# A change to a kernel

A Trainium2 kernel in raw Bass. Each change is traced through the code before it is run; then its result is given, and at the end why.

## The inputs

From the reference program:

~~~python
kernel_name = 'mk_gnn_preln_d1_gnn_r8_3109e3'
_drawn_inputs = setup_inputs
def setup_inputs(seed: int=0):
    np.random.seed(seed)
    _w = jnp.asarray
    def _rec_inputs():
        import jax
        import jax.numpy as jnp
        _gk = jax.random.key(seed)
        x = -0.0003713 + 1 * jax.random.normal(jax.random.fold_in(_gk, 1), (6250, 256), jnp.float32)
        _s = jax.random.randint(jax.random.fold_in(_gk, 2), (100000,), 0, 6250, jnp.int32)
        _d = jax.random.randint(jax.random.fold_in(_gk, 3), (100000,), 0, 6250, jnp.int32)
        _loop = jnp.arange(6250, dtype=jnp.int32)
        src = jnp.concatenate([_s, _d, _loop])
        dst = jnp.concatenate([_d, _s, _loop])
        _o = jnp.argsort(dst, stable=True)
        src = src[_o]
        dst = dst[_o]
        edge_attr_65 = 0.000166551 + 1.00014 * jax.random.normal(jax.random.fold_in(_gk, 11), (206250, 65), jnp.float32)
        return (x, src, dst, edge_attr_65)
    x, src, dst, edge_attr_65 = _rec_inputs()
    def _L0_gnn_setup():
        import jax, jax.numpy as jnp
        import numpy as np
        N_NODES = 6250
        N_EDGES = 100000
        D = 256
        F_EDGE = 64
        LN_EPS = 1e-05
        key = jax.random.key(seed)
        ks = jax.random.split(key, 12)
        s = 0.05
        return {'x': jax.random.normal(ks[0], (N_NODES, D), jnp.float32), 'edge_index': jax.random.randint(ks[1], (2, N_EDGES), 0, N_NODES, jnp.int64), 'edge_attr': jax.random.normal(ks[2], (N_EDGES, F_EDGE + 1), jnp.float32), 'W_e1': jax.random.normal(ks[3], (D, F_EDGE), jnp.float32) * s, 'b_e1': jnp.zeros((D,), jnp.float32), 'W_e2': jax.random.normal(ks[4], (D, D), jnp.float32) * s, 'b_e2': jnp.zeros((D,), jnp.float32), 'W_le': jax.random.normal(ks[5], (D, D), jnp.float32) * s, 'b_le': jnp.zeros((D,), jnp.float32), 'W_g1': jax.random.normal(ks[6], (D, D), jnp.float32) * s, 'b_g1': jnp.zeros((D,), jnp.float32), 'ln_g': jnp.ones((D,), jnp.float32), 'ln_b': jnp.zeros((D,), jnp.float32), 'W_g2': jax.random.normal(ks[7], (D, D), jnp.float32) * s, 'b_g2': jnp.zeros((D,), jnp.float32)}
    _L0_gnn_all = _L0_gnn_setup()
    _L0_gnn_in = {k: v for k, v in _L0_gnn_all.items() if k in ('W_e1', 'b_e1', 'W_e2', 'b_e2', 'W_le', 'b_le', 'W_g1', 'b_g1', 'ln_g', 'ln_b', 'W_g2', 'b_g2')}
    del _L0_gnn_all
    return {'x': x, 'src': src, 'dst': dst, 'edge_attr_65': edge_attr_65, 'L0_gnn_W_e1': _L0_gnn_in['W_e1'], 'L0_gnn_b_e1': _L0_gnn_in['b_e1'], 'L0_gnn_W_e2': _L0_gnn_in['W_e2'], 'L0_gnn_b_e2': _L0_gnn_in['b_e2'], 'L0_gnn_W_le': _L0_gnn_in['W_le'], 'L0_gnn_b_le': _L0_gnn_in['b_le'], 'L0_gnn_W_g1': _L0_gnn_in['W_g1'], 'L0_gnn_b_g1': _L0_gnn_in['b_g1'], 'L0_gnn_ln_g': _L0_gnn_in['ln_g'], 'L0_gnn_ln_b': _L0_gnn_in['ln_b'], 'L0_gnn_W_g2': _L0_gnn_in['W_g2'], 'L0_gnn_b_g2': _L0_gnn_in['b_g2']}
def setup_inputs(seed=0):
    import zlib
    import numpy as np
    out = dict(_drawn_inputs(seed))
    spreads = {'L0_gnn_b_e1': (0.0, 2.0),
     'L0_gnn_b_e2': (0.0, 0.445),
     'L0_gnn_b_le': (0.0, 0.1),
     'L0_gnn_b_g1': (0.0, 2.0),
     'L0_gnn_ln_g': (1.0, 0.2),
     'L0_gnn_ln_b': (0.0, 0.1),
     'L0_gnn_b_g2': (0.0, 0.1)}
    factors = {'edge_attr_65': 4.079, 'L0_gnn_W_e1': 4.893}
    for name, (base, spread) in spreads.items():
        noise = np.random.default_rng([zlib.crc32(name.encode()), seed]).standard_normal(out[name].shape)
        drawn = base * np.exp(spread * noise) if base else spread * noise
        out[name] = jnp.asarray(drawn.astype(out[name].dtype))
    for name, factor in factors.items():
        out[name] = (out[name] * factor).astype(out[name].dtype)
    return out
~~~

## The kernel

This version passes the check below. Parts that the changes do not touch are left out, as marked.

~~~python
import concourse.bass as bass
from concourse import mybir
from contextlib import ExitStack
F32 = mybir.dt.float32
F32R = mybir.dt.float32r
I32 = mybir.dt.int32
ALU = mybir.AluOpType
ACT = mybir.ActivationFunctionType
AX = mybir.AxisListType
N = 6250
E = 206250
D = 256
F = 64
EPS = 1e-05
P = 128
NT = 49
NP = NT * P
LAST = N - (NT - 1) * P
ST = 125
NS = E // ST
TILES = (E + P - 1) // P
FULL = E // P
TAIL = E - FULL * P
UNITS = TILES // 4
GU = 7
GROUPS = (UNITS + GU - 1) // GU
GE = GU * 4 * P
TOP = NP - P
NR = 3
NX = 4
NW = 1
NM = 4
FUSE = 7
SPLIT = 9
EDGES = 1
LATE = 8
FIRST = 8
ASIDE = 4
COUNT = 12
OWN = 9
HOLD = 2
NXT = 3
TILE_AFTER = {g: 6 * ((g - 3) // GU) + (g - 3) % GU for g in range(3, GROUPS) if (g - 3) % GU < GU - 1}
NEED = 8
NODE_GROUPS = [(4 * g, min(4, NT - 4 * g)) for g in range((NT + 3) // 4)]
def gnn(nc, x, src, dst, src_m, dst_m, pol_m, pol, first, attrT, W_e1T, b_e1, b_e1r, W_e2, b_e2, W_leT, b_le,
        W_g1T, b_g1, ln_g, ln_b, W_g2T, b_g2, out):
    ctx = ExitStack()
    with ctx:
        tables = nc.dram_tensor("gather_table", [NP, D], F32, kind="Internal").ap()
        aggd = nc.dram_tensor("aggregate_table", [NP + P, D], F32, kind="Internal").ap()
        def sb(name, shape, dt=F32, c=ctx):
            return c.enter_context(nc.sbuf_tensor(name, shape, dt))
        def sem(name, c=ctx):
            return c.enter_context(nc.semaphore(name))
        bank = [ctx.enter_context(nc.psum_tensor(f"bank{i}", [P, 512], F32)) for i in range(8)]
# ... lines 57 to 59 left out
        aggT = sb("aggT", [P, 2, NP])
# ... lines 61 to 64 left out
        g1r = sb("g1r", [P, D], F32R)
        g2r = sb("g2r", [P, D], F32R)
        onr = sb("onr", [P, P], F32R)
# ... lines 68 to 77 left out
        ble = sb("ble", [P, D])
        lng = sb("lng", [P, 2])
        lnb = sb("lnb", [P, 2])
        wg1 = sb("wg1", [P, 2, D])
        wg2 = sb("wg2", [P, 2, D])
# ... lines 83 to 85 left out
        def setup(c):
            we2 = sb("we2", [P, 2, D], F32, c)
            wle = sb("wle", [P, 2, D], F32, c)
            btmp = sb("btmp", [P, D], F32, c)
# ... lines 90 to 100 left out
            s_w = sem("s_w", c)
            s_i = sem("s_i", c)
# ... lines 103 to 127 left out
            def weights(eng):
                for dst_ap, src_ap in loads:
                    eng.dma_start(dst_ap, src_ap).then_inc(s_w, 16)
            def indices(eng):
                eng.wait_ge(s_z, 3)
                for dst_ap, src_ap in edges:
                    eng.dma_start(dst_ap, src_ap).then_inc(s_i, 16)
            def gpsimd(eng):
                eng.memset(dst_i[:, FULL:TILES], 2 * NP).then_inc(s_z, 1)
                eng.memset(sidx[:, FULL:TILES], 0).then_inc(s_z, 1)
                eng.memset(gt[:, FULL:TILES], 0.0).then_inc(s_z, 1)
                eng.memset(ones[:, :], 1.0).then_inc(s_m, 1)
                eng.memset(onr[:, :].bitcast(F32), 1.0).then_inc(s_m, 1)
                eng.memset(c2r[:, :].bitcast(F32), 0.0).then_inc(s_m, 1)
                eng.memset(g1r[:, :].bitcast(F32), 0.0).then_inc(s_m, 1)
                eng.memset(g2r[:, :].bitcast(F32), 0.0).then_inc(s_m, 1)
                eng.memset(w1r[:, 1, :].bitcast(F32), 0.0).then_inc(s_m, 1)
                eng.iota(iota_i[:, :], pattern=[[1, P]], base=0, channel_multiplier=0).then_inc(s_io, 1)
# ... lines 146 to 149 left out
            def fuse(eng):
                eng.wait_ge(s_w, 16 * len(loads))
                for k in range(2):
                    for m in range(2):
                        eng.matmul(bank[0][:, D * k:D * k + D], we2[:, m, P * k:P * k + P], wle[:, m, :],
                                   start=(m == 0), stop=(m == 1))
                for m in range(2):
                    last = eng.matmul(bank[1][:, 0:D], be2[:, m:m + 1].broadcast_to([P, P]), wle[:, m, :],
                                      start=(m == 0), stop=(m == 1))
                last.then_inc(s_c, 1)
            def count_bad(eng):
                eng.wait_ge(s_bad, 1)
                eng.wait_ge(s_m, 6)
                eng.matmul(bank[6][0:1, D:D + 1], bad[:, 0:1], ones[:, 0:1], start=True, stop=True).then_inc(s_f, 1)
            n = [0]
            def link(eng, ins):
                n[0] += 1
                ins.then_inc(s_v, 1)
                eng.wait_ge(s_v, n[0])
            def vector(eng):
                eng.wait_ge(s_io, 2)
                eng.tensor_copy(iota[:, :], iota_i[:, :])
                yield
                eng.wait_ge(s_w, 16 * len(loads))
                eng.wait_ge(s_m, 6)
                eng.tensor_copy(w1r[0:F, 0, :], w1[0:F, :])
# ... lines 176 to 180 left out
                eng.tensor_tensor(w1r[32:33, 1, :], btmp[32:33, :], btmr[32:33, :].bitcast(F32),
                                  ALU.subtract).then_inc(s_wt, 1)
                yield
                eng.wait_ge(s_c, 1)
# ... lines 185 to 190 left out
                eng.tensor_tensor(wcr[:, 1, :, :], wc[:, :, :], wcr[:, 0, :, :].bitcast(F32),
                                  ALU.subtract).then_inc(s_wt, 1)
                yield
            def slots_and_gates(eng):
                w = 4 * GU
                m = FULL // w
                sv = slot[:, 0:m * w].rearrange("p (g k) -> p g k", k=w)
                bv = base[:, 0:m].rearrange("p (g k) -> p g k", k=1).broadcast_to([P, m, w])
                eng.wait_ge(s_i, 16 * len(edges))
                eng.tensor_copy(base[:, :], first_i[:, :])
                link(eng, eng.tensor_copy(slot[:, :], dst_i[:, :]))
# ... lines 202 to 211 left out
                yield
            def aside(eng):
                eng.memset(low2[:, :], 0.0)
                eng.tensor_copy(need[:, 3:GROUPS], need_i[:, :, :].rearrange("p a b -> p (a b)")[:, 0:GROUPS - 3])
                yield
                link(eng, eng.tensor_copy(g1r[0:1, :], bg1[:, :]))
                eng.tensor_tensor(g1r[32:33, :], bg1[:, :], g1r[0:1, :].bitcast(F32), ALU.subtract)
                yield
                link(eng, eng.tensor_copy(g2r[0:1, :], bg2[:, :]))
                eng.tensor_tensor(g2r[32:33, :], bg2[:, :], g2r[0:1, :].bitcast(F32), ALU.subtract).then_inc(s_gb, 1)
                yield
                eng.tensor_reduce(low2[:, 0:1], slot[:, 0:FULL], axis=AX.X, op=ALU.max)
# ... lines 224 to 229 left out
                eng.tensor_copy(low2[0:TAIL, 2:3], slot[0:TAIL, FULL:TILES])
                link(eng, eng.tensor_copy(low2[0:TAIL, 3:4], slot[0:TAIL, FULL:TILES]))
                yield
                link(eng, eng.tensor_scalar(low2[:, 0:4:2], low2[:, 0:4:2], 0.0, None, ALU.is_gt))
                eng.tensor_scalar(low2[:, 4:5], low2[:, 4:5], 0.0, None, ALU.is_lt)
                link(eng, eng.tensor_scalar(low2[:, 1:4:2], low2[:, 1:4:2], float(1 - P), None, ALU.is_lt))
                eng.tensor_reduce(bad[:, 0:1], low2[:, :], axis=AX.X, op=ALU.max).then_inc(s_bad, 1)
                yield
            def flag(eng):
                eng.wait_ge(s_f, 1)
                eng.tensor_copy(flag_i[:, :], bank[6][0:1, D:D + 1]).then_inc(s_fl, 1)
            return {"weights": weights, "indices": indices, "gpsimd": gpsimd, "fuse": fuse, "count_bad": count_bad,
                    "vector": vector, "edges": slots_and_gates, "aside": aside, "flag": flag, "s_i": s_i, "n_i": 16 * len(edges), "s_w": s_w,
                    "n_w": 16 * len(loads)}
        s_x = [sem(f"s_x{i}") for i in range(len(NODE_GROUPS))]
        def nodes(c, tag, s_o1, s_o, again, cx):
            h = sb(f"h{tag}", [P, 2, 4, D], F32, c)
            nb = sb(f"nb{tag}", [P, NT], F32, c)
            x_sb = sb(f"x_sb{tag}", [P, NT, D], F32, cx)
            G = len(NODE_GROUPS)
            s_z = sem(f"s_z{tag}", c)
            s_bl = sem(f"s_bl{tag}", c)
            s_st = sem(f"s_st{tag}", c)
            s_ag = sem(f"s_ag{tag}", c)
            s_sq = sem(f"s_sq{tag}", c)
# ... lines 255 to 261 left out
            def loads(eng):
                for g, (t, n) in enumerate(NODE_GROUPS[:-1]):
                    eng.dma_start(x_sb[:, t:t + n, :],
                                  x[t * P:(t + n) * P, :].rearrange("(t p) d -> p t d", p=P)).then_inc(s_x[g], 16)
                    if g == 0:
                        eng.dma_start(ble[:, :], b_le[None, :].broadcast_to([P, D])).then_inc(s_bl, 16)
                eng.wait_ge(s_z, 1)
                eng.dma_start(x_sb[0:LAST, NT - 1, :], x[(NT - 1) * P:N, :]).then_inc(s_x[-1], 16)
            def stores(eng):
                for g, (t, n) in enumerate(NODE_GROUPS):
                    eng.wait_ge(s_hb, g + 1)
                    eng.dma_start(tables[t * P:(t + n) * P, :].rearrange("(t p) d -> p t d", p=P),
                                  x_sb[:, t:t + n, :]).then_inc(s_o1 if g < FIRST else s_o, 16)
                    yield g
            def vector(eng):
                eng.memset(x_sb[96:P, NT - 1, :], 0.0).then_inc(s_z, 1)
                def finish_group(g):
                    t, n = NODE_GROUPS[g]
                    eng.wait_ge(s_sq, g + 1)
                    eng.reciprocal(rs[:, t:t + n], rs[:, t:t + n]).then_inc(s_rs, 1)
                    eng.wait_ge(s_rs, g + 1)
                    eng.scalar_tensor_tensor(out=nb[:, t:t + n], in0=mv[:, t:t + n, 0], scalar=-1.0,
                                             in1=rs[:, t:t + n], op0=ALU.mult, op1=ALU.mult).then_inc(s_n, 1)
# ... lines 285 to 301 left out
                def evacuate(g):
                    t, n = NODE_GROUPS[g]
                    eng.wait_ge(s_t, g + 1)
                    for k in range(2):
                        last = eng.copy(aggT[:, k, t * P:(t + n) * P], bank[4 + 2 * (g % 2) + k][:, 0:n * P])
                    last.then_inc(s_e, 1)
                eng.wait_ge(s_id, 3)
                def root(g):
                    t, n = NODE_GROUPS[g]
                    eng.wait_ge(s_ag, g + 1)
                    eng.activation(rs[:, t:t + n], mv[:, t:t + n, 1], ACT.Sqrt, bias=eps[:, 0:1]).then_inc(s_sq, 1)
# ... lines 313 to 344 left out
            def tensor(eng):
                eng.wait_ge(s_id, 3)
                for g, (t, n) in enumerate(NODE_GROUPS):
                    eng.wait_ge(s_h, g + 1)
                    if g >= 2:
                        eng.wait_ge(s_e, g - 1)
                    for j in range(n):
                        for k in range(2):
                            last = eng.transpose(bank[4 + 2 * (g % 2) + k][:, j * P:j * P + P],
                                                 h[:, g % 2, j, k * P:k * P + P], ident[:, :])
                    last.then_inc(s_t, 1)
                    yield g
# ... lines 357 to 360 left out
        s_wg = sem("s_wg")
        s_wt = sem("s_wt")
        s_sl = sem("s_sl")
        s_gb = sem("s_gb")
# ... lines 365 to 375 left out
        def part(u):
            return raw[:, (u // 2) % NR, 512 * (u % 2):512 * (u % 2) + 512]
        def loaded(eng, u):
            eng.wait_ge(r_load[(u // 2) % NR], 32 * ((u // 2) // NR + 1))
        def load_raw(eng, n):
            w = min(1024, E - 1024 * n)
            for r in (0, F):
                eng.dma_start(raw[r:r + F, n % NR, 0:w], attrT[1:1 + F, 1024 * n:1024 * n + w]).then_inc(r_load[n % NR], 16)
        def raw_high(eng, u):
            loaded(eng, u)
            if u >= NM:
                eng.wait_ge(r_l1, 2 * (u - NM) + 2)
            eng.copy(rhi[:, u % NM, :], part(u)).then_inc(r_rh, 1)
        def raw_low(eng, u):
            loaded(eng, u)
            eng.wait_ge(r_rh, u + 1)
            eng.tensor_tensor(rlo[F:P, u % NM, :], part(u)[F:P], rhi[F:P, u % NM, :].bitcast(F32),
                              ALU.subtract).then_inc(r_rl, 1)
        def nodes_again():
            with ExitStack() as c:
# ... lines 396 to 399 left out
                def _(eng):
                    eng.wait_ge(n_o, 16 * NT)
                    b["loads"](eng)
                    for _ in b["stores"](eng):
                        pass
                    eng.wait_ge(s_ob, 16 * len(NODE_GROUPS))
                @block.scalar
                def _(eng):
                    for _ in b["scalar"](eng):
                        pass
                @block.gpsimd
                def _(eng):
                    for _ in b["gpsimd"](eng):
                        pass
                @block.tensor
                def _(eng):
                    for _ in b["tensor"](eng):
                        pass
                @block.vector
                def _(eng):
                    eng.wait_ge(n_o, 16 * NT)
                    for _ in b["vector"](eng):
                        pass
        def edge_path():
            with ExitStack() as c:
# ... lines 425 to 436 left out
                hn = sb("hn", [P, 2, D], F32, c)
                rt = sb("rt", [P, 2, 2, P], F32, c)
                hx = sb("hx", [P, NX, 4, D], F32, c)
                away = b["h"][:, 1, :, :].rearrange("p (a b) (c d) -> p a (b c) d", a=2, c=2)
# ... lines 441 to 450 left out
                r_sg = sem("r_sg", c)
                r_ev = sem("r_ev", c)
                n_x = [sem(f"n_x{i}", c) for i in range(NXT)]
                n_up = sem("n_up", c)
                n_st = sem("n_st", c)
                n_ag = sem("n_ag", c)
                n_sq = sem("n_sq", c)
                n_rs = sem("n_rs", c)
                n_hn = sem("n_hn", c)
                n_tu = sem("n_tu", c)
                n_rt = sem("n_rt", c)
                n_dn = sem("n_dn", c)
                n_y = sem("n_y", c)
                r_tr = sem("r_tr", c)
                r_ad = sem("r_ad", c)
                LA = [bank[0], bank[1]]
                LB = [bank[2], bank[3], bank[4], bank[5]]
                SG = [bank[6], bank[7]]
                def after(t):
                    return min(GU * (t // 6) + t % 6 + 3, GROUPS - 1)
                def home(t):
                    return LA[0] if t == NT - 1 else SG[after(t) % 2]
                def rows(t):
                    return LAST if t == NT - 1 else P
                def seeds(u):
                    return u - 1 + u // 2
                block = c.enter_context(nc.Block())
                @block.sync
                def _(eng):
                    def x_load(t):
                        if t >= NXT:
                            eng.wait_ge(n_o, 16 * (t - NXT + 1))
                        eng.dma_start(xt[0:rows(t), t % NXT, :], x[t * P:t * P + rows(t), :]).then_inc(n_x[t % NXT], 16)
                    def store(t):
                        eng.wait_ge(n_y, t + 1)
                        eng.dma_start(out[t * P:t * P + rows(t), :], xt[0:rows(t), t % NXT, :]).then_inc(n_o, 16)
                    b["loads"](eng)
                    a["weights"](eng)
                    load_raw(eng, 0)
                    for g in b["stores"](eng):
                        if g == EDGES:
                            a["indices"](eng)
                        if g == LATE:
                            load_raw(eng, 1)
                    load_raw(eng, 2)
                    eng.dma_start(wg1[:, :, :], W_g1T.rearrange("(k p) n -> p k n", p=P)).then_inc(s_wg, 16)
                    eng.dma_start(wg2[:, :, :], W_g2T.rearrange("(k p) n -> p k n", p=P)).then_inc(s_wg, 16)
                    eng.wait_ge(s_o1, 16 * FIRST)
                    for t in range(NXT):
                        x_load(t)
                    place = {(GU * g + 23) // 2: t for g, t in TILE_AFTER.items()}
                    done = 0
                    for n in range(NR, (UNITS + 1) // 2):
                        eng.wait_ge(r_rl, 2 * (n - NR) + 2)
                        load_raw(eng, n)
                        if n in place:
                            done = place[n] + 1
                            if done >= 2:
                                x_load(done + 1)
                            store(done - 1)
                    for t in range(done, NT):
                        if t >= 1 and t + 2 < NT:
                            x_load(t + 2)
                        store(t)
                @block.gpsimd
                def _(eng):
                    a["gpsimd"](eng)
                    for _ in b["gpsimd"](eng):
                        pass
                    eng.wait_ge(a["s_i"], a["n_i"])
                    eng.wait_ge(s_o1, 16 * FIRST)
                    eng.wait_ge(s_oa, 16 * (len(NODE_GROUPS) - FIRST))
                    for u in range(UNITS):
                        if u >= NX and u % NW == 0:
# ... lines 525 to 531 left out
                def _(eng):
                    def hidden_high(u):
                        if u >= 2:
                            eng.wait_ge(r_l2, 2 * (u - 2) + 2)
                        for k in range(2):
                            eng.wait_ge(r_l1, 2 * u + k + 1)
                            eng.activation(hh[:, u % 2, k, :], LA[k][:, :], ACT.Relu).then_inc(r_hh, 1)
                    def seed(u):
                        eng.wait_ge(r_ml, 2 * (u - 2) + 2)
                        for q in range(u % 2, 2):
                            eng.copy(LB[(2 * u + q) % 4][:, :].rearrange("p (j n) -> p j n", j=2),
                                     c2[:, :].rearrange("p (a n) -> p a n", a=1).broadcast_to([P, 2, D])).then_inc(r_sd, 1)
                    def message_high(u, q):
                        if u >= 2:
                            eng.wait_ge(r_sg, u - 1)
                        eng.wait_ge(r_t, 2 * u + q + 1)
                        eng.activation(mh[:, u % 2, 2 * q:2 * q + 2, :],
                                       LB[(2 * u + q) % 4][:, :].rearrange("p (j n) -> p j n", j=2),
                                       ACT.Relu).then_inc(r_mh, 1)
                    def onehot(u):
                        if u >= 2:
                            eng.wait_ge(r_oh, u - 1)
                        for j in range(4):
                            t = 4 * u + j
                            last = eng.activation(away[:, u % 2, j, :], iota[:, :], ACT.Abs, bias=slot[:, t:t + 1])
                        last.then_inc(r_aw, 1)
                    def onehot_end(u):
                        eng.wait_ge(r_aw, u + 1)
                        if u >= 3:
                            eng.wait_ge(r_sg, u - 2)
                        eng.activation(oh[:, u % 3, :, :], away[:, u % 2, :, :], ACT.Relu, bias=1.0,
                                       scale=-1.0).then_inc(r_oh, 1)
                    def window_out(g):
                        eng.wait_ge(r_sg, min(GU * g + GU, UNITS))
                        if g >= 2:
                            eng.wait_ge(r_tr, g - 1)
                        eng.copy(agw[:, g % 2, :], SG[g % 2][:, 0:D]).then_inc(r_ev, 1)
                    def root(t):
                        eng.wait_ge(n_ag, t + 1)
                        eng.activation(rs[:, t:t + 1], mv[:, t:t + 1, 1], ACT.Sqrt, bias=eps[:, 0:1]).then_inc(n_sq, 1)
                    def lift(t):
                        eng.wait_ge(n_tu, t + 1)
                        if t == 0:
                            eng.wait_ge(a["s_w"], a["n_w"])
                        if t >= 2:
                            eng.wait_ge(n_dn, t - 1)
                        for k in range(2):
                            last = eng.activation(rt[:, t % 2, k, :], home(t)[:, D + k * P:D + k * P + P], ACT.Relu,
                                                  bias=lnb[:, k:k + 1], scale=lng[:, k:k + 1])
                        last.then_inc(n_rt, 1)
# ... lines 582 to 589 left out
                    eng.wait_ge(s_sl, 1)
                    eng.wait_ge(b["s_hb"], len(NODE_GROUPS) - 1)
                    onehot(0)
                    onehot_end(0)
                    raw_high(eng, 2)
                    eng.wait_ge(s_wt, 2)
                    for u in range(UNITS):
                        if u + 1 < UNITS:
# ... lines 598 to 623 left out
                def _(eng):
                    def hidden_low(u):
                        if u >= 2:
                            eng.wait_ge(r_l2, 2 * (u - 2) + 2)
                        for k in range(2):
                            eng.wait_ge(r_hh, 2 * u + k + 1)
                            eng.scalar_tensor_tensor(out=hl[:, u % 2, k, :], in0=LA[k][:, :], scalar=0.0,
                                                     in1=hh[:, u % 2, k, :].bitcast(F32),
                                                     op0=ALU.max, op1=ALU.subtract).then_inc(r_hl, 1)
                    def total(u, q):
                        eng.wait_ge(r_l2, 2 * u + q + 1)
                        for j in range(2):
                            t = 4 * u + 2 * q + j
                            eng.wait_ge(r_hx[t % (4 * NX)], 16 * (t // (4 * NX) + 1))
                            b = LB[(2 * u + q) % 4][:, D * j:D * j + D]
                            last = eng.scalar_tensor_tensor(out=b, in0=b, scalar=gt[:, t:t + 1],
                                                            in1=hx[:, u % NX, 2 * q + j, :],
                                                            op0=ALU.mult, op1=ALU.add)
                        last.then_inc(r_t, 1)
                    def message_low(u):
                        if u >= 2:
                            eng.wait_ge(r_sg, u - 1)
                        for q in range(2):
                            eng.wait_ge(r_mh, 2 * u + q + 1)
                            eng.scalar_tensor_tensor(out=ml[:, u % 2, 2 * q:2 * q + 2, :],
                                                     in0=LB[(2 * u + q) % 4][:, :].rearrange("p (j n) -> p j n", j=2),
                                                     scalar=0.0,
                                                     in1=mh[:, u % 2, 2 * q:2 * q + 2, :].bitcast(F32),
                                                     op0=ALU.max, op1=ALU.subtract).then_inc(r_ml, 1)
                    def window_add(g):
                        b0 = eng.value_load(base_i[0:1, g:g + 1], min_val=0, max_val=TOP)
                        eng.wait_ge(r_tr, g + 1)
                        if g == 0:
                            eng.wait_ge(b["s_e"], len(NODE_GROUPS))
                        if g >= 1:
                            eng.wait_ge(r_ad, g)
                        to = aggT[:, :, bass.ds(b0, P)]
                        eng.tensor_tensor(to, to, SG[g % 2][:, D:D + 2 * P].rearrange("p (k n) -> p k n", k=2),
                                          ALU.add).then_inc(r_ad, 1)
                    def stats(t):
                        eng.wait_ge(n_up, t + 1)
                        eng.bn_stats(st[:, t, :], home(t)[:, 0:D]).then_inc(n_st, 1)
                    def moments(t):
                        eng.wait_ge(n_st, t + 1)
                        eng.bn_aggr(mv[:, t, :], st[:, t, :]).then_inc(n_ag, 1)
                    def invert(t):
                        eng.wait_ge(n_sq, t + 1)
                        eng.reciprocal(rs[:, t:t + 1], rs[:, t:t + 1]).then_inc(n_rs, 1)
                    def norm(t):
                        eng.wait_ge(n_rs, t + 1)
                        if t >= 2:
                            eng.wait_ge(n_tu, t - 1)
                        eng.tensor_scalar(hn[:, t % 2, :], home(t)[:, 0:D], mv[:, t, 0:1], rs[:, t:t + 1],
                                          ALU.subtract, ALU.mult).then_inc(n_hn, 1)
                    def finish(t):
                        eng.wait_ge(n_dn, t + 1)
                        eng.wait_ge(n_x[t % NXT], 16 * (t // NXT + 1))
                        r = rows(t)
                        eng.tensor_tensor(xt[0:r, t % NXT, :], home(t)[0:r, 0:D], xt[0:r, t % NXT, :],
                                          ALU.add).then_inc(n_y, 1)
                    eng.memset(rlo[0:F, :, :].bitcast(F32), 1.0).then_inc(r_one, 1)
                    own = a["vector"](eng)
                    for step in b["vector"](eng):
                        if OWN <= step < OWN + 3:
                            next(own)
                    for _ in own:
                        pass
                    raw_low(eng, 0)
                    raw_low(eng, 1)
                    own = a["edges"](eng)
                    next(own)
                    next(own)
                    aside = a["aside"](eng)
                    hidden_low(0)
                    for _ in own:
                        pass
                    raw_low(eng, 2)
                    for u in range(UNITS):
                        t = TILE_AFTER.get(u // GU - 1)
                        if u + 1 < UNITS:
                            hidden_low(u + 1)
                        if u % GU == 4 and t is not None:
                            stats(t)
                        if u % GU == 5 and t is not None:
                            norm(t)
                        total(u, 0)
                        if u % GU == 4 and t is not None:
                            moments(t)
                        total(u, 1)
                        if u % GU == 0 and u // GU - 2 in TILE_AFTER:
                            finish(TILE_AFTER[u // GU - 2])
                        if u + 3 < UNITS:
                            raw_low(eng, u + 3)
                        message_low(u)
                        if u % GU == 4 and t is not None:
                            invert(t)
                        if u % GU == 1 and u >= GU:
                            window_add(u // GU - 1)
                        if u >= ASIDE:
                            next(aside, None)
                        if u == COUNT + 1:
                            a["flag"](eng)
                    stats(NT - 3)
                    moments(NT - 3)
                    window_add(GROUPS - 1)
                    invert(NT - 3)
                    norm(NT - 3)
                    for t in (NT - 2, NT - 1):
                        stats(t)
                        moments(t)
                    for t in (NT - 2, NT - 1):
                        invert(t)
                        norm(t)
                    finish(NT - 3)
                    finish(NT - 2)
                    finish(NT - 1)
                @block.tensor
                def _(eng):
                    c2w = c2r[:, :].rearrange("p (a n) -> p a n", a=1).broadcast_to([P, 2, D])
                    def first_layer(u):
                        eng.wait_ge(r_rl, u + 1)
                        if u == 0:
                            eng.wait_ge(r_one, 1)
                            eng.wait_ge(s_wt, 1)
                        for k in range(2):
                            if u >= 1:
                                eng.wait_ge(r_hl, 2 * (u - 1) + k + 1)
                            eng.matmul(LA[k][:, :], w1r[:, 0, k * P:k * P + P], rhi[:, u % NM, :], start=True, stop=False)
                            eng.matmul(LA[k][:, :], w1r[:, 1, k * P:k * P + P], rlo[:, u % NM, :],
                                       start=False, stop=True).then_inc(r_l1, 1)
                    def second_layer(u):
                        eng.wait_ge(r_hh, 2 * u + 2)
                        eng.wait_ge(r_hl, 2 * u + 2)
                        if u == 0:
                            eng.wait_ge(s_wt, 2)
                        if u == 1:
                            eng.wait_ge(b["s_e"], len(NODE_GROUPS))
                        for q in range(2):
                            seeded = u >= 2 and (q == 1 or u % 2 == 0)
# ... lines 763 to 779 left out
                    def segment(u):
                        g = u // GU
                        eng.wait_ge(r_ml, 2 * u + 2)
                        eng.wait_ge(r_oh, u + 1)
                        if u % GU == 0 and g - 2 in TILE_AFTER:
                            eng.wait_ge(n_y, TILE_AFTER[g - 2] + 1)
                        elif u % GU == 0 and g >= 2:
                            eng.wait_ge(r_ad, g - 1)
                        if u == 2 * GU:
                            eng.wait_ge(s_fl, 1)
                        ends = u % GU == GU - 1 or u == UNITS - 1
                        for j in range(4):
                            for i in range(2):
                                last = eng.matmul(SG[g % 2][:, 0:D], oh[:, u % 3, j, :], mhl[:, u % 2, j, i, :],
                                                  start=(u % GU == 0 and j == 0 and i == 0), stop=(ends and j == 3 and i == 1))
                        last.then_inc(r_sg, 1)
                    def window_turn(g):
                        eng.wait_ge(r_ev, g + 1)
                        for k in range(2):
                            last = eng.transpose(SG[g % 2][:, D + k * P:D + k * P + P], agw[:, g % 2, k * P:k * P + P], ident[:, :])
                        last.then_inc(r_tr, 1)
                    def up(t, k):
                        if k == 0:
                            if t == 0:
                                eng.wait_ge(s_wg, 32)
                                eng.wait_ge(s_gb, 1)
                            eng.wait_ge(r_ad, after(t) + 1)
                            eng.matmul(home(t)[:, 0:D], onr[:, :], g1r[:, :], start=True, stop=False)
                        last = eng.matmul(home(t)[:, 0:D], aggT[:, k, t * P:t * P + P], wg1[:, k, :], start=False, stop=(k == 1))
                        if k == 1:
                            last.then_inc(n_up, 1)
                    def turn(t):
                        eng.wait_ge(n_hn, t + 1)
                        for k in range(2):
                            last = eng.transpose(home(t)[:, D + k * P:D + k * P + P], hn[:, t % 2, k * P:k * P + P], ident[:, :])
                        last.then_inc(n_tu, 1)
                    def down(t, k):
                        if k == 0:
                            eng.wait_ge(n_rt, t + 1)
                            eng.matmul(home(t)[:, 0:D], onr[:, :], g2r[:, :], start=True, stop=False)
                        last = eng.matmul(home(t)[:, 0:D], rt[:, t % 2, k, :], wg2[:, k, :], start=False, stop=(k == 1))
                        if k == 1:
                            last.then_inc(n_dn, 1)
                    for g in b["tensor"](eng):
                        if g == FUSE:
                            a["fuse"](eng)
                    first_layer(0)
                    for u in range(UNITS):
                        t = TILE_AFTER.get(u // GU - 1)
                        if u + 1 < UNITS:
                            first_layer(u + 1)
                        if u % GU == 0 and u // GU - 2 in TILE_AFTER:
                            down(TILE_AFTER[u // GU - 2], 1)
                        second_layer(u)
                        if u >= 1:
                            segment(u - 1)
                        if u % GU == 1 and u >= GU:
                            window_turn(u // GU - 1)
                        if u % GU == 2 and t is not None:
                            up(t, 0)
                        if u % GU == 3 and t is not None:
                            up(t, 1)
                        if u % GU == 5 and t is not None:
                            turn(t)
                        if u % GU == 6 and t is not None:
                            down(t, 0)
                        if u == COUNT:
                            a["count_bad"](eng)
                    segment(UNITS - 1)
                    window_turn(GROUPS - 1)
                    turn(NT - 3)
                    for t in (NT - 2, NT - 1):
                        up(t, 0)
# ... lines 853 to 860 left out
        def general_path(tag):
            with ExitStack() as c:
# ... lines 863 to 890 left out
                with nc.Block() as block:
                    @block.vector
                    def _(eng):
                        eng.memset(zz[:, :, :], 0.0).then_inc(s0, 1)
                        eng.wait_ge(s2, 1)
                        eng.tensor_copy(tr[:, :], tr_i[:, :])
                    @block.gpsimd
                    def _(eng):
                        eng.memset(low[:, :], 1.0).then_inc(s1, 1)
                        eng.iota(tr_i[:, :], pattern=[[0, 1]], base=NP, channel_multiplier=1).then_inc(s2, 1)
                        eng.wait_ge(s1, 1)
                        eng.affine_select(out=low[:, :], in_=low[:, :], compare_op=ALU.is_gt, fill=0.0,
                                          base=0, pattern=[[-1, P]], channel_multiplier=1)
                    @block.sync
                    def _(eng):
                        eng.wait_ge(s0, 1)
                        for t in range(0, NT + 1, 2):
                            eng.dma_start(aggd[t * P:(t + 2) * P, :].rearrange("(t p) d -> p t d", p=P),
                                          zz[:, :, :]).then_inc(s3, 16)
                        eng.wait_ge(s3, 16 * len(range(0, NT + 1, 2)))
                sl = sem(f"s_l{tag}", c)
                sg = sem(f"s_ga{tag}", c)
# ... lines 913 to 921 left out
                with nc.Fori(0, NS) as i:
                    with nc.Block() as block:
                        @block.sync
                        def _(eng):
                            for s in every:
                                eng.sem_clear(s)
                        @block.gpsimd
                        def _(eng):
                            eng.dma_reset(range(sg.num, sg.num + 1))
                            eng.dma_reset(range(s_sc.num, s_sc.num + 1))
                            eng.sem_clear(sg)
                            eng.sem_clear(s_sc)
                    with nc.Block() as block:
                        @block.sync
                        def _(eng):
                            e0 = i * ST
                            eng.dma_start(raw[:, :], attrT[1:1 + F, bass.ds(e0, ST)]).then_inc(sl, 16)
                            eng.dma_start(pl[:, :], pol[bass.ds(e0, ST)][:, None]).then_inc(sl, 16)
                            eng.dma_start(si[:, :], src[bass.ds(e0, ST)][:, None]).then_inc(sl, 16)
                            eng.dma_start(di[:, :], dst[bass.ds(e0, ST)][:, None]).then_inc(sl, 16)
                            eng.dma_start(dbi[:, :], dst[bass.ds(e0, ST)][None, :].broadcast_to([ST, ST])).then_inc(sl, 16)
                        @block.gpsimd
                        def _(eng):
                            eng.wait_ge(sl, 80)
                            eng.indirect_dma_start(out=hx[:, :], out_offset=None, in_=tables,
                                                   in_offset=bass.IndirectOffsetOnAxis(ap=si[:, 0:1], axis=0)).then_inc(sg, 16)
                            eng.wait_ge(s_ss, 1)
                            eng.indirect_dma_start(out=aggd,
                                                   out_offset=bass.IndirectOffsetOnAxis(ap=ti[:, 0:1], axis=0),
                                                   in_=ssum[:, :], in_offset=None, compute_op=ALU.add).then_inc(s_sc, 16)
                            eng.wait_ge(s_sc, 16)
                        @block.tensor
                        def _(eng):
                            eng.wait_ge(sl, 80)
                            for k in range(2):
                                last = eng.matmul(bank[k][:, 0:ST], w1[0:F, k * P:k * P + P], raw[:, :], start=True, stop=True)
                            last.then_inc(s_l1, 1)
                            eng.wait_ge(s_hid, 1)
                            for k in range(2):
                                eng.matmul(bank[2][0:ST, 0:D], hid[:, k, :], wc[:, k, :], start=(k == 0), stop=False)
                            eng.matmul(bank[2][0:ST, 0:D], ones[0:1, 0:ST], c2[0:1, :], start=False, stop=True).then_inc(s_l2, 1)
                            eng.wait_ge(s_ms, 1)
                            eng.matmul(bank[3][0:ST, 0:D], eq[:, :], msr[:, :], start=True, stop=True).then_inc(s_sum, 1)
                        @block.scalar
                        def _(eng):
                            eng.wait_ge(s_l1, 1)
                            for k in range(2):
                                last = eng.activation(hid[:, k, :], bank[k][:, 0:ST], ACT.Relu, bias=b1[:, k:k + 1])
                            last.then_inc(s_hid, 1)
# ... lines 971 to 973 left out
                            def link(ins):
                                n[0] += 1
                                ins.then_inc(s_v, 1)
                                eng.wait_ge(s_v, n[0])
# ... lines 978 to 1002 left out
                    def _(eng):
                        for t in range(NT):
                            if t >= 2:
                                eng.wait_ge(s_at, t - 1)
                            eng.dma_start(ag[:, t % 2, :], aggd[t * P:(t + 1) * P, :]).then_inc(s_al[t % 2], 16)
                    @block.tensor
                    def _(eng):
                        for t in range(NT):
                            eng.wait_ge(s_al[t % 2], 16 * (t // 2 + 1))
                            if t >= 2:
                                eng.wait_ge(s_ad, t - 1)
                            for k in range(2):
                                last = eng.transpose(bank[t % 2][:, k * P:k * P + P], ag[:, t % 2, k * P:k * P + P], ident[:, :])
                            last.then_inc(s_at, 1)
                    @block.vector
                    def _(eng):
                        for t in range(NT):
                            eng.wait_ge(s_at, t + 1)
                            to = aggT[:, :, t * P:(t + 1) * P]
                            eng.tensor_tensor(to, bank[t % 2][:, 0:2 * P].rearrange("p (k n) -> p k n", k=2), to,
                                              ALU.add).then_inc(s_ad, 1)
        def node_update():
            with ExitStack() as c:
# ... lines 1026 to 1040 left out
                def rows(t):
                    return LAST if t == NT - 1 else P
                @block.sync
                def _(eng):
                    for t in range(NT):
                        r = rows(t)
                        if t >= 1:
                            eng.wait_ge(u_o, 16 * t)
                        eng.dma_start(xt[0:r, :], x[t * P:t * P + r, :]).then_inc(u_x, 16)
                        eng.wait_ge(u_y, t + 1)
                        eng.dma_start(out[t * P:t * P + r, :], xt[0:r, :]).then_inc(u_o, 16)
                    eng.wait_ge(u_o, 16 * NT)
                @block.tensor
                def _(eng):
                    for t in range(NT):
# ... lines 1056 to 1059 left out
                        eng.matmul(bank[0][:, 0:D], aggT[:, 1, t * P:t * P + P], wg1[:, 1, :], start=False,
                                   stop=True).then_inc(u_up, 1)
                        eng.wait_ge(u_hn, t + 1)
                        if t >= 1:
# ... lines 1064 to 1071 left out
                        eng.matmul(bank[2][:, 0:D], rt[:, 0, :], wg2[:, 0, :], start=False, stop=False)
                        eng.matmul(bank[2][:, 0:D], rt[:, 1, :], wg2[:, 1, :], start=False, stop=True).then_inc(u_dn, 1)
                @block.scalar
                def _(eng):
                    for t in range(NT):
                        eng.wait_ge(u_ag, t + 1)
                        eng.activation(rs[:, t:t + 1], mv[:, t:t + 1, 1], ACT.Sqrt, bias=eps[:, 0:1]).then_inc(u_sq, 1)
                        eng.wait_ge(u_tu, t + 1)
                        if t >= 1:
                            eng.wait_ge(u_dn, t)
                        for k in range(2):
                            last = eng.activation(rt[:, k, :], bank[1][:, k * P:k * P + P], ACT.Relu,
                                                  bias=lnb[:, k:k + 1], scale=lng[:, k:k + 1])
                        last.then_inc(u_rt, 1)
# ... lines 1086 to 1103 left out
        def stored():
            with nc.Block() as block:
                @block.sync
                def _(eng):
                    eng.wait_ge(n_o, 16 * NT)
# ... lines 1109 to 1116 left out
def kernel(**inputs):
# ... lines 1118 to 1138 left out
    for name, a in data:
        a = _np.ascontiguousarray(a)
        arrays[f"in_{name}"] = a
        args.append(nc.dram_tensor(f"in_{name}", a.shape, _mybir.dt.from_np(a.dtype), kind="ExternalInput").ap())
    o = nc.dram_tensor("out_0", (N, D), _mybir.dt.float32, kind="ExternalOutput").ap()
# ... lines 1144 to 1147 left out
~~~

## The check

Each version is built for the chip and then run in the instruction-level simulator with its race detector on. The run must end, and the outputs must be finite and agree with the reference within bounds. A version can fail by a data race, a semaphore race, a deadlock, NaN or inf, wrong values, a read of memory that it has not written, or a refusal by the build. The simulator fills memory that was never written with NaN and refuses most reads of bytes that still belong to an earlier tile. The race detector takes semaphore waits and drains, with what follows from them, as order. Queue order serves between TensorE's matmuls and transposes, except in the row-tile case below; on another engine it does not order a compute instruction's write after an earlier compute instruction's read, whatever the distance. It also counts as data races, when nothing orders them, two engines on one PSUM bank and 32-partition quadrant, reads included; two matmuls from different row tiles of one tiling mode into one bank and quadrant; and two Pool instructions in which different Q7 cores both read or both write the same 16 partitions, the cores being counted from each operand's start partition. A wait on an engine's compute instruction covers its earlier compute instructions. Most reads of SBUF or PSUM bytes last written under another tensor's name are refused, padding included.

## Change 1, to the kernel above

~~~diff
--- before.py
+++ after.py
@@ -239,7 +239,7 @@
                 eng.wait_ge(s_f, 1)
                 eng.tensor_copy(flag_i[:, :], bank[6][0:1, D:D + 1]).then_inc(s_fl, 1)
             return {"weights": weights, "indices": indices, "gpsimd": gpsimd, "fuse": fuse, "count_bad": count_bad,
-                    "vector": vector, "edges": slots_and_gates, "aside": aside, "flag": flag, "s_i": s_i, "n_i": 16 * len(edges), "s_w": s_w,
+                    "vector": vector, "edges": slots_and_gates, "aside": aside, "flag": flag, "s_i": s_i, "n_i": 16 * len(edges), "s_w": s_w, "btmp": btmp,
                     "n_w": 16 * len(loads)}
         s_x = [sem(f"s_x{i}") for i in range(len(NODE_GROUPS))]
         def nodes(c, tag, s_o1, s_o, again, cx):
@@ -460,6 +460,8 @@
                 n_tu = sem("n_tu", c)
                 n_rt = sem("n_rt", c)
                 n_dn = sem("n_dn", c)
+                n_s1 = sem("n_s1", c)
+                n_s2 = sem("n_s2", c)
                 n_y = sem("n_y", c)
                 r_tr = sem("r_tr", c)
                 r_ad = sem("r_ad", c)
@@ -495,6 +497,9 @@
                     load_raw(eng, 2)
                     eng.dma_start(wg1[:, :, :], W_g1T.rearrange("(k p) n -> p k n", p=P)).then_inc(s_wg, 16)
                     eng.dma_start(wg2[:, :, :], W_g2T.rearrange("(k p) n -> p k n", p=P)).then_inc(s_wg, 16)
+                    eng.wait_ge(s_wt, 1)
+                    eng.dma_start(ble[:, :], b_g1[None, :].broadcast_to([P, D])).then_inc(s_wg, 16)
+                    eng.dma_start(a["btmp"][:, :], b_g2[None, :].broadcast_to([P, D])).then_inc(s_wg, 16)
                     eng.wait_ge(s_o1, 16 * FIRST)
                     for t in range(NXT):
                         x_load(t)
@@ -675,6 +680,14 @@
                             eng.wait_ge(n_tu, t - 1)
                         eng.tensor_scalar(hn[:, t % 2, :], home(t)[:, 0:D], mv[:, t, 0:1], rs[:, t:t + 1],
                                           ALU.subtract, ALU.mult).then_inc(n_hn, 1)
+                    def seed_up(t):
+                        if t == 0:
+                            eng.wait_ge(s_wg, 64)
+                        eng.wait_ge(r_ev, after(t) + 1)
+                        eng.tensor_copy(home(t)[:, 0:D], ble[:, :]).then_inc(n_s1, 1)
+                    def seed_down(t):
+                        eng.wait_ge(n_hn, t + 1)
+                        eng.tensor_copy(home(t)[:, 0:D], a["btmp"][:, :]).then_inc(n_s2, 1)
                     def finish(t):
                         eng.wait_ge(n_dn, t + 1)
                         eng.wait_ge(n_x[t % NXT], 16 * (t // NXT + 1))
@@ -702,6 +715,8 @@
                         t = TILE_AFTER.get(u // GU - 1)
                         if u + 1 < UNITS:
                             hidden_low(u + 1)
+                        if u % GU == 2 and t is not None:
+                            seed_up(t)
                         if u % GU == 4 and t is not None:
                             stats(t)
                         if u % GU == 5 and t is not None:
@@ -709,6 +724,8 @@
                         total(u, 0)
                         if u % GU == 4 and t is not None:
                             moments(t)
+                        if u % GU == 5 and t is not None:
+                            seed_down(t)
                         total(u, 1)
                         if u % GU == 0 and u // GU - 2 in TILE_AFTER:
                             finish(TILE_AFTER[u // GU - 2])
@@ -725,15 +742,19 @@
                             a["flag"](eng)
                     stats(NT - 3)
                     moments(NT - 3)
+                    seed_up(NT - 2)
+                    seed_up(NT - 1)
                     window_add(GROUPS - 1)
                     invert(NT - 3)
                     norm(NT - 3)
+                    seed_down(NT - 3)
                     for t in (NT - 2, NT - 1):
                         stats(t)
                         moments(t)
                     for t in (NT - 2, NT - 1):
                         invert(t)
                         norm(t)
+                        seed_down(t)
                     finish(NT - 3)
                     finish(NT - 2)
                     finish(NT - 1)
@@ -801,23 +822,23 @@
                     def up(t, k):
                         if k == 0:
                             if t == 0:
-                                eng.wait_ge(s_wg, 32)
-                                eng.wait_ge(s_gb, 1)
+                                eng.wait_ge(s_wg, 64)
                             eng.wait_ge(r_ad, after(t) + 1)
-                            eng.matmul(home(t)[:, 0:D], onr[:, :], g1r[:, :], start=True, stop=False)
-                        last = eng.matmul(home(t)[:, 0:D], aggT[:, k, t * P:t * P + P], wg1[:, k, :], start=False, stop=(k == 1))
+                            eng.wait_ge(n_s1, t + 1)
+                        last = eng.matmul(home(t)[:, 0:D], aggT[:, k, t * P:t * P + P], wg1[:, k, :], start=False, stop=(k == 1),
+                                          skip_group_check=True)
                         if k == 1:
                             last.then_inc(n_up, 1)
                     def turn(t):
-                        eng.wait_ge(n_hn, t + 1)
+                        eng.wait_ge(n_s2, t + 1)
                         for k in range(2):
                             last = eng.transpose(home(t)[:, D + k * P:D + k * P + P], hn[:, t % 2, k * P:k * P + P], ident[:, :])
                         last.then_inc(n_tu, 1)
                     def down(t, k):
                         if k == 0:
                             eng.wait_ge(n_rt, t + 1)
-                            eng.matmul(home(t)[:, 0:D], onr[:, :], g2r[:, :], start=True, stop=False)
-                        last = eng.matmul(home(t)[:, 0:D], rt[:, t % 2, k, :], wg2[:, k, :], start=False, stop=(k == 1))
+                        last = eng.matmul(home(t)[:, 0:D], rt[:, t % 2, k, :], wg2[:, k, :], start=False, stop=(k == 1),
+                                          skip_group_check=True)
                         if k == 1:
                             last.then_inc(n_dn, 1)
                     for g in b["tensor"](eng):
~~~

### Trace

1. Hunks, in the diff's order.
   - `setup` exports `btmp`, SBUF [P, D].
   - `edge_path` gains semaphores `n_s1` and `n_s2`.
   - Sync waits `s_wt` >= 1, then loads b_g1 into `ble` and b_g2 into `btmp`, taking `s_wg` to 64.
   - Vector gains `seed_up` and `seed_down`, which write `home(t)[:, 0:D]` in PSUM.
   - The unit loop calls `seed_up` at u % 7 == 2 and `seed_down` at u % 7 == 5.
   - The vector tail calls `seed_up(NT - 2)` and `seed_up(NT - 1)` before `window_add(GROUPS - 1)`, and `seed_down` after each `norm`.
   - Tensor `up`, `turn` and `down` lose their bias matmuls with `start=True`. `up` loses the wait on `s_gb`, and `turn` waits `n_s2` in place of `n_hn`.

2. Constants. TILES = 1612, UNITS = 403, GROUPS = 58. SG is banks 6 and 7, LA[0] is bank 0. `TILE_AFTER` runs from g = 3 (t = 0) to g = 56 (t = 46) and g = 57 (t = 47). `after(t)` inverts it: after(0) = 3, after(46) = 56, after(47) = 57. For t = 48 the min gives 57, and `home(48)` is bank 0.

3. Can the load into `ble` overtake its readers? Vector reaches `s_wt` = 1 during the node steps 9 to 11, so that wait alone would leave later groups open. The sync stream has by then gone through all of `b["stores"]`, whose last wait is `s_hb` >= 13. The printed stores read `x_sb` after that count. The instruction that adds `ble` is in a left-out part of `nodes`. On the printed lines the 13 groups are complete before the load.

4. Can the load into `btmp` overtake a reader? The last printed reader is `eng.tensor_tensor(w1r[32:33, 1, :], btmp[32:33, :], ...)`, which carries the first `s_wt` increment. A wait on it covers vector's earlier instructions. Lines 185 to 190 of `vector` are left out and are not guessed at. Both loads are 128 partitions by 1 KiB with matching shapes, and no SBUF tensor is added. The readers wait `s_wg` >= 64, the sum of all four DMAs, so that no partial count can pass.

5. Are the new vector instructions legal? Each is an fp32 copy from SBUF to PSUM, 256 columns in a 512-column bank. The Trainium skill, in its PSUM page, allows VectorE 4-byte writes to PSUM. Legal.

6. First trip of `seed_up`, t = 0, group 3, home bank 7, u = 30. At u = 29, vector ran `window_add(3)`, with `eng.wait_ge(r_tr, g + 1)`, so `r_tr` >= 4 held: both transposes of `window_turn(3)` in bank 7 were complete. At u = 30 `seed_up(0)` waits `r_ev` >= 4, covering scalar's read of bank 7. Segments of group 4 write bank 6. `up(0, 0)` waits `n_s1` >= 1, so tensor does not touch bank 7 while vector writes. No conflict in this trip.

7. Middle trip, t = 6: after = 10, bank 6, u = 79. `window_add(10)` at u = 78 has waited `r_tr` >= 11, and the seed follows. The same holds through t = 46: `window_add(56)` at u = 400, `seed_up(46)` at u = 401. Counts of `n_s1` rise by one per tile in tile order, as `up` expects. There are no duplicated increments.

8. Middle trip of `seed_down`. It waits `n_hn` >= t + 1, so `norm` has read columns 0:256 and written `hn`. It then overwrites those columns. `turn(t)` waits `n_s2` >= t + 1, which follows `n_hn`, so `hn` is ready and tensor writes the bank only after the copy. `lift` reads the bank after `n_tu`, and `down(t, 0)` after `n_rt`. Closed by these waits.

9. Do any of the new waits close a cycle? `up(0, 0)` stands behind `segment(29)` in the tensor queue, while `seed_up(0)` at u = 30 stands behind `hidden_low(31)`, fed by `first_layer(31)`, which tensor issued before. Vector's wait on `r_ev` needs only scalar. The dropped `s_gb` wait leaves an unused signal. No cycle appears in the printed lines.

10. Last trip: the tail. After the loop the vector order is `stats(46)`, `moments(46)`, `seed_up(47)`, `seed_up(48)`, then `window_add(57)`. The latest `window_add` in the loop is g = 56, so vector has seen `r_tr` >= 57 only. `seed_up(47)` waits `r_ev` >= 58 and writes bank 7, columns 0:256, all four quadrants. Tensor runs `segment(402)` and then `window_turn(57)`, whose only wait is `eng.wait_ge(r_ev, g + 1)`, again 58, and which transposes into bank 7, columns 256:512.

11. Does anything else order those two? `stats(46)` waits `n_up` >= 47, from `up(46, 1)` at u = 402, ahead of `window_turn(57)` in the queue. `moments` waits `n_st`, vector's own. The 58th `r_ev` increment comes from scalar's `window_out(57)`, released by `r_sg` = 403, which precedes the transposes. `window_turn(57)` waits for no `n_s1`. The wait `r_tr` >= 58 in `window_add(57)` comes after `seed_up(47)`. So one scalar instruction releases both, and nothing orders vector's write against tensor's transposes in one bank and quadrant. The Trainium skill's PSUM page counts two engines on one bank and quadrant as a collision even at disjoint columns.

12. `seed_up(48)` writes bank 0. Vector's own `hidden_low(402)` and scalar's `hidden_high(402)` reads precede `r_hl` and the message chain, and `first_layer` has no unit 403. Ordered through `r_sg` = 403.

13. Does the seed survive into the sum? `up(t, 0)` now has `start=False`, so it adds only where the has_written bits are set. The segment matmuls set them for columns 0:256, but the transposes of `window_turn` run in the same bank afterwards. The node loop transposes again into the same columns of banks 4 to 7 with no other matmul between, so a transpose there must overwrite. If it does so with the start flag, it clears the whole bank's bits; the PSUM page says vector writes do not set them. `up(t, 0)` would then overwrite b_g1, and `down(t, 0)` after `turn(t)` would drop b_g2. With b_g1 at spread 2.0 the outputs would be far off. The flag is not printed, so this is likely rather than proven, and it shows only in a final comparison.

14. Weighing. The unordered pair of step 10, `seed_up(47)` against `window_turn(57)` in bank 7, exists on every schedule and would be reported while the kernel runs. The lost biases of step 13 would appear as wrong values only after the run. The forecast is a data race on the PSUM bank, with wrong values as the second candidate.

Verdict before the run: it fails with a data race (chance of passing: 3 in 100).

### Result

The version failed with a data race.

~~~text
PsumBankConflict: PSUM bank conflict (core 0): PE WRITE(bank7) and the earlier DVE WRITE(bank7) both use PSUM bank 7, partitions 0-31, and nothing orders them: the earlier instruction is DVE instruction #4174 and engine PE is only synchronized with DVE instructions through #4173.
Prior Instruction I-27871 : DVE TensorCopy wait:S[r_ev]>=58 out=[dt.float32@bank7_set:[[512, 128], [1, 256]]] in=[dt.float32@ble_set:[[256, 128], [1, 256]]]  update:S[n_s1]++1
Current Instruction I-47094 :  PE Matmult wait:S[r_ev]>=58 out=[dt.float32@bank7_set+256:[[512, 128], [1, 128]]] in=[dt.float32@ident_set:[[128, 128], [1, 128]], dt.float32@agw_set+256:[[512, 128], [1, 128]]] start_tensor_calc=True stop_tensor_calc=True is_transpose=True tile_size=(128, 128) tile_position=(0, 0) 
Prior Instruction Traceback:
  File 
~~~

## Trying a fix

Steps 10 and 11 name this pair: DVE #4174 is `seed_up(47)`, the PE `Matmult` with `is_transpose=True` is `window_turn(57)`, both released by `r_ev` >= 58 on bank 7. The printed `start_tensor_calc=True` also settles step 13's flag: seeds would be lost. Adding the biases after `n_up` and `n_dn` mends both.

~~~diff
--- before.py
+++ after.py
@@ -667,5 +667,5 @@
                                           ALU.add).then_inc(r_ad, 1)
                     def stats(t):
-                        eng.wait_ge(n_up, t + 1)
+                        eng.wait_ge(n_s1, t + 1)
                         eng.bn_stats(st[:, t, :], home(t)[:, 0:D]).then_inc(n_st, 1)
                     def moments(t):
@@ -684,11 +684,11 @@
                         if t == 0:
                             eng.wait_ge(s_wg, 64)
-                        eng.wait_ge(r_ev, after(t) + 1)
-                        eng.tensor_copy(home(t)[:, 0:D], ble[:, :]).then_inc(n_s1, 1)
+                        eng.wait_ge(n_up, t + 1)
+                        eng.tensor_tensor(home(t)[:, 0:D], home(t)[:, 0:D], ble[:, :], ALU.add).then_inc(n_s1, 1)
                     def seed_down(t):
-                        eng.wait_ge(n_hn, t + 1)
-                        eng.tensor_copy(home(t)[:, 0:D], a["btmp"][:, :]).then_inc(n_s2, 1)
+                        eng.wait_ge(n_dn, t + 1)
+                        eng.tensor_tensor(home(t)[:, 0:D], home(t)[:, 0:D], a["btmp"][:, :], ALU.add).then_inc(n_s2, 1)
                     def finish(t):
-                        eng.wait_ge(n_dn, t + 1)
+                        eng.wait_ge(n_s2, t + 1)
                         eng.wait_ge(n_x[t % NXT], 16 * (t // NXT + 1))
                         r = rows(t)
@@ -716,7 +716,6 @@
                         if u + 1 < UNITS:
                             hidden_low(u + 1)
-                        if u % GU == 2 and t is not None:
+                        if u % GU == 4 and t is not None:
                             seed_up(t)
-                        if u % GU == 4 and t is not None:
                             stats(t)
                         if u % GU == 5 and t is not None:
@@ -725,8 +724,7 @@
                         if u % GU == 4 and t is not None:
                             moments(t)
-                        if u % GU == 5 and t is not None:
-                            seed_down(t)
                         total(u, 1)
                         if u % GU == 0 and u // GU - 2 in TILE_AFTER:
+                            seed_down(TILE_AFTER[u // GU - 2])
                             finish(TILE_AFTER[u // GU - 2])
                         if u + 3 < UNITS:
@@ -741,13 +739,12 @@
                         if u == COUNT + 1:
                             a["flag"](eng)
+                    seed_up(NT - 3)
                     stats(NT - 3)
                     moments(NT - 3)
-                    seed_up(NT - 2)
-                    seed_up(NT - 1)
                     window_add(GROUPS - 1)
                     invert(NT - 3)
                     norm(NT - 3)
-                    seed_down(NT - 3)
                     for t in (NT - 2, NT - 1):
+                        seed_up(t)
                         stats(t)
                         moments(t)
@@ -755,8 +752,7 @@
                         invert(t)
                         norm(t)
+                    for t in (NT - 3, NT - 2, NT - 1):
                         seed_down(t)
-                    finish(NT - 3)
-                    finish(NT - 2)
-                    finish(NT - 1)
+                        finish(t)
                 @block.tensor
                 def _(eng):
@@ -825,11 +821,9 @@
                                 eng.wait_ge(s_wg, 64)
                             eng.wait_ge(r_ad, after(t) + 1)
-                            eng.wait_ge(n_s1, t + 1)
-                        last = eng.matmul(home(t)[:, 0:D], aggT[:, k, t * P:t * P + P], wg1[:, k, :], start=False, stop=(k == 1),
-                                          skip_group_check=True)
+                        last = eng.matmul(home(t)[:, 0:D], aggT[:, k, t * P:t * P + P], wg1[:, k, :], start=(k == 0), stop=(k == 1))
                         if k == 1:
                             last.then_inc(n_up, 1)
                     def turn(t):
-                        eng.wait_ge(n_s2, t + 1)
+                        eng.wait_ge(n_hn, t + 1)
                         for k in range(2):
                             last = eng.transpose(home(t)[:, D + k * P:D + k * P + P], hn[:, t % 2, k * P:k * P + P], ident[:, :])
@@ -838,6 +832,5 @@
                         if k == 0:
                             eng.wait_ge(n_rt, t + 1)
-                        last = eng.matmul(home(t)[:, 0:D], rt[:, t % 2, k, :], wg2[:, k, :], start=False, stop=(k == 1),
-                                          skip_group_check=True)
+                        last = eng.matmul(home(t)[:, 0:D], rt[:, t % 2, k, :], wg2[:, k, :], start=(k == 0), stop=(k == 1))
                         if k == 1:
                             last.then_inc(n_dn, 1)
~~~

Each bias is now added in PSUM by vector after the last matmul of its sum, so no seed depends on written bits. `n_up` for tile 47 follows `window_turn(57)` in the queue, which orders bank 7. The waits stand where `stats` and `finish` already waited, so a deadlock is unlikely. Tile 46 gets its add in the tail. The main risk is the left-out tensor tail and the reuse of `btmp`, which the failing run had already read without complaint. Chance of passing: 88 in 100.

The patched version passed the check.

The run confirms that the patched version passes; it was not run on a chip. Within the printed lines the patch cures the race and no longer needs written bits to survive from before each sum. No run tested the two parts apart, so lost biases were never shown. It keeps the biases off TensorE but gives up seeding ahead of the matmuls: each add now stands between `n_up` and `stats`, or `n_dn` and `finish`. `aside` still builds the `g1r` and `g2r` biases, which the edge path's printed matmuls no longer read.

## Why change 1 failed

By the message and the Trainium skill's PSUM page, two engines on one bank and quadrant need an order, even at disjoint columns. Before the change no vector instruction touched bank 7 here ahead of the `r_tr` wait. By the same page vector writes set no bits, and a matmul with `start=False` overwrites where they are clear; the bias matmuls had `start=True`. On a chip overlapping accesses raise `PSUM_COLLISION`, and a colliding vector write is mostly dropped (not run).

The trace in hindsight. The forecast was right, and by the right cause, in steps 10 and 11. One detail of step 1 is false: it lists `turn` among the functions that lose a bias matmul, but `turn` never had one and only its wait changed. No later step rests on it. Step 9 is loose where it says that vector's wait on `r_ev` needs only scalar: `window_out(3)` itself waits `r_sg` and `r_tr` from tensor. Those increments come before `up(0, 0)` in the tensor queue, so they close no cycle. The deciding steps 10 and 11 hold. Recounted: `GROUPS` 58, `UNITS` 403, u = 30, 79 and 401.

Step 13 left the transpose's flag open, and the message prints it as set. The `start=False` matmul in `up` then likely overwrites the seed in banks 6 and 7, and `down` likewise after `turn` (not run). Step 13 is too wide for t = 48: on the printed lines bank 0 keeps its bits until `turn`, so likely only b_g2 is lost there. The patched version lacks this fault: `up` and `down` start with `start=(k == 0)`, and the biases are added to the finished sums.

Step 3 rested on left-out readers of `ble`, step 4 on left-out lines of `vector`.

To carry over. When a bias matmul becomes a VectorE write into a PSUM bank, check the tail separately: the loop's order may come from an earlier wait on TensorE's transposes that the tail issues only afterwards. Check too whether a transpose or any other matmul with the start flag set, in that bank and quadrant, has cleared the bits the seed relies on.
